# A change to a kernel

A Trainium2 kernel in raw Bass. Each change is traced through the code before it is run; then its result is given, and at the end why.

## The inputs

From the reference program:

~~~python
kernel_name = 'mk_gnn_ffn_d2_gnn_r16_5e4a3f'
~~~

The reference program's inputs, by name, type and shape:

~~~text
x: float32 [3125, 256]
src: int32 [53125]
dst: int32 [53125]
L0_gnn_Wl0: float32 [256, 512]
L0_gnn_bl0: float32 [512]
L0_gnn_Wr0: float32 [256, 512]
L0_gnn_gamma0: float32 [512]
L0_gnn_beta0: float32 [512]
L0_gnn_Wl1: float32 [512, 512]
L0_gnn_bl1: float32 [512]
L0_gnn_Wr1: float32 [512, 512]
L0_gnn_gamma1: float32 [512]
L0_gnn_beta1: float32 [512]
L0_gnn_Wl2: float32 [512, 256]
L0_gnn_bl2: float32 [256]
L0_gnn_Wr2: float32 [512, 256]
L0_gnn_gamma2: float32 [256]
L0_gnn_beta2: float32 [256]
L0_ffn_W_fx: float32 [256, 512]
L0_ffn_b_fx: float32 [512]
L0_ffn_W_x: float32 [256, 512]
L0_ffn_b_x: float32 [512]
L0_ffn_W_slice: float32 [64, 64]
L0_ffn_b_slice: float32 [64]
L0_ffn_W_q: float32 [64, 64]
L0_ffn_W_k: float32 [64, 64]
L0_ffn_W_v: float32 [64, 64]
L0_ffn_W_out: float32 [512, 256]
L0_ffn_b_out: float32 [256]
L0_ffn_temperature: float32 [1, 8, 1, 1]
L1_gnn_W1: float32 [256, 256]
L1_gnn_b1: float32 [256]
L1_gnn_W2: float32 [256, 256]
L1_gnn_b2: float32 [256]
L1_gnn_a: float32 [1]
L1_ffn_Wr: float32 [256, 8]
L1_ffn_br: float32 [8]
L1_ffn_ln_g: float32 [8, 256]
L1_ffn_ln_b: float32 [8, 256]
L1_ffn_W1: float32 [8, 256, 1024]
L1_ffn_b1: float32 [8, 1024]
L1_ffn_W2: float32 [8, 1024, 256]
L1_ffn_b2: float32 [8, 256]
~~~

## The kernel

This version passes the check below. Parts that the changes do not touch are left out, as marked.

~~~python
import concourse.bass as bass
from concourse import mybir
from contextlib import ExitStack, contextmanager
P = 128
N = 3125
EDGES = 53125
F = 256
HID = 512
T = -(-N // P)
TAIL = N - (T - 1) * P
BT = 5
NB = T // BT
BC = BT * P
TURNS = 3
XT = -(-TURNS * BT * BC // (2 * 256))
HB = BC // 2
EC = -(-EDGES // P)
GQ = 8
GE = GQ * P
NG = EC // GQ
RW = 512
# ... lines 22 to 27 stand in the diff
ASIZE = NB * P * AROW
EPS = 1e-5
LN_SCALE = 1024.0
BN_BOUND = 56.0
HEADS, DH, G = 8, 64, 64
EXPERTS, EH = 8, 1024
CAP = 256
CHUNKS = (2 * N + EXPERTS * (CAP - 1)) // CAP
SLOTS = CHUNKS * CAP
CT = CAP // P
SC = SLOTS // P
TR = 4 * P
EK = EH // P
EV = EK + 4
fp32, fp16, i32, u32 = mybir.dt.float32, mybir.dt.float16, mybir.dt.int32, mybir.dt.uint32
ALU, ACT, AX = mybir.AluOpType, mybir.ActivationFunctionType, mybir.AxisListType
class Order:
    def __init__(self, eng, sem):
        self.eng, self.sem, self.base, self.n, self.turn, self.per = eng, sem, 0, 0, None, 0
    def mark(self, ins):
        ins.then_inc(self.sem, 1)
        self.n += 1
    def settle(self):
        if self.turn is None:
            self.eng.wait_ge(self.sem, self.base + self.n)
        else:
            self.eng.wait_ge(self.sem, self.turn * self.per + (self.base + self.n))
# ... lines 55 to 70 left out
def build(nc, x, src, dst, w, out):
    ctx = ExitStack()
    with ctx:
# ... lines 74 to 81 left out
        at_flat = dram("at_counts", (ASIZE + GE, 1), fp16)
        odd_flat = dram("odd_counts", (ASIZE + GE, 1), fp16)
        ad_flat = dram("ad_counts", (ASIZE, 1), fp16)
        at = at_flat[0:ASIZE, :].rearrange("(b p r) a -> p b (r a)", b=NB, p=P)
        odd = odd_flat[0:ASIZE, :].rearrange("(b p r) a -> p b (r a)", b=NB, p=P)
# ... lines 87 to 92 left out
        harena = sb("harena", [P, 12864])
# ... lines 94 to 103 left out
        ident = sb("ident", [P, P])
# ... lines 105 to 124 left out
        h16 = harena[:, :].bitcast(fp16)
        def halves(d):
            return (runs(h16[:, 0:T * d], a=T), runs(h16[:, T * d:2 * T * d], a=T))
        tfeat = tarena[:, 0:4 * T * P].rearrange("p (f n) -> p f n", f=4)
        zeros16 = tarena[:, :].bitcast(fp16)[:, 0:AROW]
        deginv = late[:, :]
        ps = ctx.enter_context(nc.psum_tensor("ps", [P, 8, 512], fp32))
        ps16 = ps[:, :, :].bitcast(fp16)
        turned_rows16 = xrows[:, :, :].rearrange("p t c -> p (t c)").bitcast(fp16)
        odd_chunk = [turned_rows16[:, k * BT * BC:(k + 1) * BT * BC] for k in range(2)]
        turned = [runs(turned_rows16[:, s * BT * BC:(s + 1) * BT * BC], a=BT) for s in range(TURNS)]
        eint = harena[0:ER, 6432:6432 + 3 * RW].bitcast(i32).rearrange("p (a c) -> p a c", a=3)
        eflt = harena[0:ER, 7968:7968 + 4 * RW].rearrange("p (a c) -> p a c", a=4)
        ekeyT = harena[0:ER, 10016:10016 + RW]
        in_block = harena[0:ER, 11300:11300 + NB]
# ... lines 140 to 146 stand in the diff
        weight_ps = ps[:, 4:8, :].rearrange("p k c -> p (k c)")[:, 0:2 * GE - P]
        krow = ring[:, 2752:2752 + LOOK * GE].rearrange("p (a c) -> p a c", a=LOOK)
        ejunk = [late[:, q * GE // 2:(q + 1) * GE // 2].bitcast(fp16) for q in range(6)] + [
            ring[:, 6848 + q * GE // 2:6848 + (q + 1) * GE // 2].bitcast(fp16) for q in range(GQ - 6)]
        ecount = ring[:, 7872:7872 + 4 * GQ].rearrange("p (a c) -> p a c", a=4)
        eshift = ring[:, 7904:7904 + 4 * GQ].rearrange("p (a c) -> p a c", a=4)
        eidx = harena[:, 10600:10600 + EC].bitcast(i32)
        evalue = harena[:, 11016:11016 + EC // 2].bitcast(fp16)
        etrash_i = ring[:, 8000:8000 + GQ].bitcast(i32)
        etrash = ring[:, 8008:8008 + GQ]
        wx_in = tarena[:, 8192:8192 + 2 * HID].rearrange("p (a c) -> p a c", a=2)
        wxT = tarena[0:DH, 9216:9216 + HEADS * F].rearrange("p (h d) -> p h d", h=HEADS)
        wsl = tarena[0:DH, 11264:11264 + G]
        bxT = tarena[0:DH, 11328:11328 + HEADS]
        temp_row = tarena[0:1, 11336:11336 + HEADS]
# ... lines 162 to 217 left out
        ids = harena[0:1, 7760:7760 + CHUNKS].bitcast(i32)
# ... lines 219 to 229 left out
        slot_i, column_i = (harena[:, 9810 + k * 2 * T:9810 + (k + 1) * 2 * T].bitcast(i32) for k in range(2))
# ... lines 231 to 235 left out
        from_row, to_row = (harena[:, 10464 + k * SC:10464 + (k + 1) * SC].bitcast(i32) for k in (3, 4))
        const_i = harena[:, 10784:10784 + P].bitcast(i32)
        node_i = harena[:, 10912:10912 + T].bitcast(i32)
        trash_i = harena[:, 10944:10944 + SC].bitcast(i32)
        total, ends, starts = (harena[:, 9928 + k * EXPERTS:9928 + (k + 1) * EXPERTS] for k in range(3))
        chunks_i = harena[:, 9960:9960 + EXPERTS].bitcast(i32)
        chunk_no_i = harena[0:1, 9968:9968 + CHUNKS].bitcast(i32)
        chunk_no, chunk_of = harena[0:1, 10000:10000 + CHUNKS], harena[0:1, 10032:10032 + CHUNKS]
        passed = harena[0:1, 10064:10064 + CHUNKS * EXPERTS].rearrange("p (c e) -> p c e", c=CHUNKS)
        consts_ready, filled, edges_in, x_in, zero_ready, zeroed = map(sem, (
            "consts_ready", "filled", "edges_in", "x_in", "zero_ready", "zeroed"))
        fold_in, fold_pe, fold_dve = map(sem, ("fold_in", "fold_pe", "fold_dve"))
        keys_dve, key_stored = map(sem, ("keys_dve", "key_stored"))
        krow_in = [sem(f"krow_in{s}") for s in range(LOOK)]
        compared, idx_ready, even_added, odd_added, tables_summed = map(sem, ("compared", "idx_ready", "even_groups_added", "odd_groups_added", "tables_summed"))
# ... lines 251 to 313 left out
        @block.sync
        def _(sp):
            sp.wait_ge(filled, 2)
            cut = (ER - 1) * RW
            for a, e in ((0, src), (1, dst)):
                for p0, p1 in ((0, 96), (96, ER - 1)):
                    sp.dma_start(eint[p0:p1, a, :], e[p0 * RW:p1 * RW].rearrange("(p c) -> p c", c=RW)).then_inc(edges_in, 16)
                sp.dma_start(eint[ER - 1:ER, a, 0:EDGES - cut], e[cut:EDGES].rearrange("(p c) -> p c", p=1)).then_inc(edges_in, 16)
            sp.dma_start(wx_in, w["L0_ffn_W_x"].rearrange("(d p) f -> p d f", p=P)).then_inc(fold_in, 16)
            sp.dma_start(wsl, w["L0_ffn_W_slice"]).then_inc(fold_in, 16)
            sp.dma_start(bxT, w["L0_ffn_b_x"].rearrange("(h c) -> c h", c=DH), allow_slow_non_contiguous=True).then_inc(fold_in, 16)
            sp.dma_start(temp_row, w["L0_ffn_temperature"].rearrange("a h b c -> a (h b c)")).then_inc(fold_in, 16)
            sp.dma_start(bsl_row, w["L0_ffn_b_slice"].rearrange("(a g) -> a g", a=1)).then_inc(fold_in, 16)
            sp.wait_ge(keys_dve, 1)
            sp.dma_start(key_rows.rearrange("(p c) -> p c", c=RW), ekeyT).then_inc(key_stored, 16)
# ... lines 329 to 335 stand in the diff
                for s in range(LOOK):
# ... lines 337 to 343 stand in the diff
                    sp.dma_start(chunk_flat[q], table[:, bass.ds(b, 1), q * BT * BC:(q + 1) * BT * BC].rearrange("p o e -> p (o e)")).then_inc(chunk_in[q], 16)
            for n in range(NB * NB):
                b, q = n // NB, n % NB
                part = slice(q * BT * BC, (q + 1) * BT * BC)
                if q == 0:
                    for k, added in enumerate((even_added, odd_added)):
                        landed = sp.value_load(release[:, k, b:b + 1], min_val=GROUP, max_val=NG * GROUP)
                        sp.nop(nofuse=True)
                        sp.wait_ge(added, landed)
                        sp.nop(nofuse=True)
                sp.wait_ge(chunk_used[q], b + 1)
                if n >= NB:
                    sp.wait_ge(sum_out[(n - NB) % 2], 16 * ((n - NB) // 2 + 1))
                sp.dma_start(chunk_flat[q], at[:, b, part]).then_inc(chunk_in[q], 16)
                if n >= 2:
                    sp.wait_ge(tables_summed, n - 1)
                sp.dma_start(odd_chunk[n % 2], odd[:, b, part]).then_inc(odd_in[n % 2], 16)
            for k in range(2):
                sp.wait_ge(sum_out[k], 16 * len(range(k, NB * NB, 2)))
            for l in range(1, 3):
                with sp.Fori(0, NB) as b:
                    for k in range(PASSES[l]):
                        load_chunks(at, b, b * PASSES[l] + (FIRST[l] + k + 1))
# ... lines 367 to 369 left out
            for c in range(4):
                with sp.Fori(0, NB) as b:
                    load_chunks(at if c % 2 == 0 else ad, b, b + (FIRST[3] + c * NB + 1))
# ... lines 373 to 383 left out
            def load_rows(c, s):
                e = bass.ds(sp.value_load(ids[:, bass.ds(c, 1)], min_val=0, max_val=EXPERTS - 1), 1)
# ... lines 386 to 393 left out
            with sp.Fori(1, CHUNKS // 2) as g:
                for s in range(2):
                    sp.wait_ge(e_gelu, g * (2 * EK) + (s * EK - EK + 1))
                    sp.nop(nofuse=True)
                    e = load_rows(g * 2 + s, s)
                    sp.wait_ge(e_y, g * 2 + (s + 1))
                    sp.nop(nofuse=True)
# ... lines 401 to 407 left out
        def _(pool):
            o = Order(pool, pool_order)
            nc.gpsimd.memset(eint[:, 0:2, :], T * P - 1).then_inc(filled, 1)
            o.mark(nc.gpsimd.iota(row_group_i, pattern=[[0, 1]], base=RW, channel_multiplier=RW))
            nc.gpsimd.memset(xrows[:, T - 1, :], 0.0).then_inc(filled, 1)
            for q in range(NB):
                pool.sem_inc(chunk_used[q], 1)
            o.mark(nc.gpsimd.memset(ident[:, :], 0.0))
            o.mark(nc.gpsimd.memset(tri[:, :], 1.0))
            o.mark(nc.gpsimd.memset(rowmask[:, :], 1.0))
            o.mark(nc.gpsimd.memset(eweight, float(GE + 1)))
            o.mark(nc.gpsimd.memset(ones[:, :], 1.0))
            o.mark(nc.gpsimd.memset(ones16[:, :], 1.0))
            o.mark(nc.gpsimd.iota(const_i, pattern=[[1, P]], base=0, channel_multiplier=0))
            o.mark(nc.gpsimd.iota(node_i, pattern=[[P, T]], base=1, channel_multiplier=1))
            o.mark(nc.gpsimd.iota(trash_i.rearrange("p (a b) -> p a b", b=TR // P), pattern=[[0, SC * P // TR], [P, TR // P]], base=T * P + 1, channel_multiplier=1))
            o.mark(nc.gpsimd.iota(etrash_i, pattern=[[P, GQ]], base=ASIZE, channel_multiplier=1))
            o.settle()
            o.mark(nc.gpsimd.affine_select(out=ident[:, :], in_=ident[:, :], compare_op=ALU.not_equal, fill=1.0, base=0,
                                           pattern=[[-1, P]], channel_multiplier=1))
            o.mark(nc.gpsimd.affine_select(out=tri[:, :], in_=tri[:, :], compare_op=ALU.is_gt, fill=0.0, base=0,
                                           pattern=[[1, P]], channel_multiplier=-1))
            o.mark(nc.gpsimd.affine_select(out=rowmask[:, T - 1:T], in_=rowmask[:, T - 1:T], compare_op=ALU.is_gt, fill=0.0,
                                           base=TAIL, pattern=[[0, 1]], channel_multiplier=-1))
            o.mark(nc.gpsimd.tensor_copy(lane[:, :], const_i))
            o.mark(nc.gpsimd.tensor_copy(node_no[:, :], node_i))
            o.mark(nc.gpsimd.tensor_copy(trash_row[:, :], trash_i))
            o.mark(nc.gpsimd.affine_select(out=eweight, in_=eweight, compare_op=ALU.is_gt, fill=1.0, base=GE - P,
# ... lines 436 to 460 stand in the diff
            pool.dma_start(wl2, w["L0_gnn_Wl1"].rearrange("(d p) f -> p d f", p=P)).then_inc(wl1_in, 16)
            pool.wait_ge(ent[1][5], NB * 8 + 1)
            pool.dma_start(wr3, w["L0_gnn_Wr2"].rearrange("(d p) f -> p d f", p=P)).then_inc(w2_in, 16)
            pool.dma_start(wl3, w["L0_gnn_Wl2"].rearrange("(d p) f -> p d f", p=P)).then_inc(w2_in, 16)
            pool.wait_ge(chunk_used[NB - 1], FIRST[3] + 1)
            pool.wait_ge(agg[2][0], 2 * NB + 2)
            pool.dma_start(wout, w["L0_ffn_W_out"].rearrange("(h c) o -> c h o", c=DH)).then_inc(late_w, 16)
            pool.dma_start(wfx, w["L0_ffn_W_fx"].rearrange("(d p) f -> p d f", p=P)).then_inc(late_w, 16)
            for k, name in enumerate("qkv"):
                pool.dma_start(wqkv[:, k, :], w[f"L0_ffn_W_{name}"]).then_inc(late_w, 16)
            pool.dma_start(bfx, w["L0_ffn_b_fx"].rearrange("(a c) -> a c", a=1)).then_inc(late_w, 16)
            pool.dma_start(bout, w["L0_ffn_b_out"].partition_broadcast(P)).then_inc(late_w, 16)
            for k in range(2):
                pool.dma_start(wconv[k], w[f"L1_gnn_W{k + 1}"].rearrange("(d p) f -> p d f", p=P)).then_inc(late_w, 16)
                pool.dma_start(bconv[k], w[f"L1_gnn_b{k + 1}"].partition_broadcast(P)).then_inc(late_w, 16)
# ... lines 476 to 482 left out
            with pool.Fori(0, NB) as b:
                for i in range(BT):
                    pool.wait_ge(f_sw, b * BT + (i + 1))
                    pool.wait_ge(f_sum, b * BT + (i + 1))
                    pool.nop(nofuse=True)
                    nc.gpsimd.tensor_tensor(weight_sum, weight_sum, sweight[:, i % 3, :], ALU.add).then_inc(f_sum, 1)
            pool.wait_ge(late_w, 16 * 17)
            nc.gpsimd.tensor_tensor(xrows[:, :, :], xrows[:, :, :], bout.unsqueeze(1).to_broadcast([P, T, F]), ALU.add).then_inc(f_bias, 1)
            rows, tps = conv[0:2]
            pool.wait_ge(c_h, NB)
            with pool.Fori(0, NB) as b:
                for i in range(BT):
                    pool.wait_ge(tps, b * BT + (T + i + 1))
                    pool.nop(nofuse=True)
# ... lines 497 to 499 left out
            pool.sem_inc(y_used, 2)
# ... lines 501 to 511 left out
            for c in range(CHUNKS):
# ... lines 513 to 515 left out
                pool.wait_ge(e_y, c + 3)
                for i in range(CT):
                    j = c * CT + i
                    nc.gpsimd.indirect_dma_start(out=x_sum, out_offset=bass.IndirectOffsetOnAxis(ap=to_row[:, j:j + 1], axis=0),
                                                 in_=yrow[c % 2][:, i, :], in_offset=None, compute_op=ALU.add).then_inc(y_added, 16)
                pool.wait_ge(y_added, 16 * CT * (c + 1))
                pool.sem_inc(y_used, 1)
        @block.scalar
        def _(act):
            def wait(s, value):
                act.wait_ge(s, value)
                if not isinstance(value, int):
                    act.nop(nofuse=True)
            for l in range(3):
                act.sem_inc(ent[l][1], 1)
# ... lines 531 to 548 stand in the diff
            def bn_sqrt(k, n):
                wait(ln_var, k)
                nc.scalar.activation(bn_k[:, 1, 0:n], bn_k[:, 0, 0:n], ACT.Sqrt).then_inc(ln_std, 1)
            def products_done(b, fo):
                rps, rdone = ent[0][5:7]
                wait(rps, b * 4 + (fo + 2))
                k = 2 * (fo % 2)
                nc.scalar.activation(two(tfeat[:, fo, nodes(b)]), ps[:, k:k + 2, 0:HB],
                                     ACT.Identity, bias=vec[0][:, 0, fo:fo + 1]).then_inc(rdone, 1)
            def half_nodes(b, h):
                return bass.ds(b * BC + h * HB, HB)
            def half_relu(l, b, h):
                nfo = DIMS[l][1]
                if not isinstance(b, int) or b > 0:
                    wait(ent[l][5], (b - 1) * (2 * nfo) + ((h + 1) * nfo + 1))
# ... lines 564 to 576 left out
            wait(zeroed, 2 * 16 * (NB + 1))
# ... lines 578 to 589 left out
            for n in range(NB * NB):
# ... lines 591 to 594 left out
                act.dma_start(at[:, b, q * BT * BC:(q + 1) * BT * BC], chunk_flat[q]).then_inc(sum_out[n % 2], 16)
# ... lines 596 to 602 left out
            def turn_adjacency(first, end):
                for n in range(first, end):
# ... lines 605 to 607 left out
                    for j in range(BT):
                        t = sb_ * BT + j
                        act.dma_start_transpose(turned[s][:, :, j * P:(j + 1) * P], at[:, db, t * BC:(t + 1) * BC]).then_inc(ad_turned[s], 16)
# ... lines 611 to 614 left out
            for l in (1, 2):
# ... lines 616 to 645 left out
                if l == 1:
                    wait(c_sum, 1)
                    nc.scalar.activation(w3norm, ps[:, 7, 200:201], ACT.Sqrt, scale=float(HID)).then_inc(c_norm, 1)
# ... lines 649 to 655 left out
            act.sem_inc(f_tcp, 1)
            act.sem_inc(f_swc, 2)
            for s in (conv[2], r_tcp, e_gelu):
                act.sem_inc(s, 1)
# ... lines 660 to 682 left out
            nc.scalar.activation(wnorm, ps[:, 7, 200:202], ACT.Sqrt, scale=float(F)).then_inc(c_norm, 1)
            def conv_rows(k):
# ... lines 685 to 688 left out
                def high(t, i):
                    wait(xps, t + (k * T + 1))
                    nc.scalar.activation(conv_halves[0][0][:, bass.ds(t, 1), 0:F], ps[:, 2 + i % 2, 0:F].unsqueeze(1), ACT.Copy, scale=sc[:, 0:1]).then_inc(hi, 1)
                wait(sc_ready, 3 + k)
                three_stages(act.Fori(1, NB), copy, high, nothing)
            for c in range(4):
                if c == 0:
                    wait(c_ones, 2)
                if c % 2 == 0:
                    conv_rows(c // 2)
                    with act.Fori(0, NB) as b:
                        for i in range(BT):
                            wait(c_deg, b * BT + (c // 2 * T + i + 1))
                            nc.scalar.activation(conv_halves[1][0][:, bass.ds(b * BT + i, 1), 0:F], ps[:, i, 0:F].unsqueeze(1),
# ... lines 703 to 722 left out
        def _(dve):
            o = Order(dve, dve_order)
            V = nc.vector
            V.memset(zeros16[:, 0:ZW], 0.0).then_inc(zero_ready, 1)
            for s in (ent[0][2], ent[1][2], ent[2][2], ent[3][1], degdone):
                dve.sem_inc(s, 1)
            for l in range(3):
                dve.sem_inc(agg[l][0], 2)
                dve.sem_inc(agg[l][2], 1)
            def step(ins):
                o.mark(ins)
                o.settle()
            dve.wait_ge(edges_in, 16 * 6)
            step(V.tensor_scalar(eint[:, 2, :], eint[:, 0, :], 7, None, ALU.arith_shift_right))
            o.mark(V.tensor_copy(eflt[:, 0:3, :], eint[:, 0:3, :]))
            o.settle()
            step(V.tensor_scalar(eflt[:, 3, :], eflt[:, 1, :], float(BC), None, ALU.is_ge))
            for k in range(2, NB):
                step(V.scalar_tensor_tensor(out=eflt[:, 3, :], in0=eflt[:, 1, :], scalar=float(k * BC), in1=eflt[:, 3, :], op0=ALU.is_ge, op1=ALU.add))
# ... lines 742 to 753 stand in the diff
            step(V.tensor_scalar(temp_row, temp_row, 0.1, 5.0, ALU.max, ALU.min))
            V.reciprocal(rtemp[0:1, :], temp_row).then_inc(fold_dve, 1)
            dve.wait_ge(fold_pe, 2)
            V.tensor_copy(wxT.rearrange("p h d -> p (h d)"), ps[0:DH, 1:5, :].rearrange("p k c -> p (k c)")).then_inc(fold_dve, 1)
            dve.wait_ge(fold_pe, 3)
            V.tensor_copy(rtemp, ps[:, 7, 0:HEADS]).then_inc(fold_dve, 1)
            dve.wait_ge(fold_pe, 4)
            dve.wait_ge(fold_dve, 3)
            o.mark(V.tensor_tensor(bias_raw.rearrange("p (h g) -> p h g", h=HEADS), ps[0:1, 7, :].rearrange("p (h g) -> p h g", h=HEADS),
                                   bsl_row.unsqueeze(1).to_broadcast([1, HEADS, G]), ALU.add))
            for d in range(2):
                V.tensor_tensor(wxs[:, d, :].rearrange("p (h g) -> p h g", h=HEADS), ps[:, 5 + d, :].rearrange("p (h g) -> p h g", h=HEADS),
                                rtemp.unsqueeze(2).to_broadcast([P, HEADS, G]), ALU.mult).then_inc(fold_dve, 1)
            o.settle()
            o.mark(V.tensor_tensor(slice_bias[:, :].rearrange("p (h g) -> p h g", h=HEADS), bias_raw.rearrange("p (h g) -> p h g", h=HEADS),
                                   rtemp[0:1, :].unsqueeze(2).to_broadcast([1, HEADS, G]), ALU.mult))
            dve.wait_ge(fold_dve, 5)
            step(V.tensor_copy(weight_ps, eweight))
            def norm_variance(tiles):
# ... lines 773 to 777 left out
                o.settle()
# ... lines 779 to 782 left out
            def row_stats(t):
                dve.nop(nofuse=True)
                r = bass.ds(t, 1)
                o.mark(V.bn_stats(ln_st[:, r, :].rearrange("p o s -> p (o s)"), xrows[:, r, :].rearrange("p o c -> p (o c)")))
            def layernorm_stats(k):
                o.settle()
# ... lines 789 to 794 left out
            def half_scale(k, cols):
                V.tensor_reduce(sc[:, 2:3], amax[:, 0:cols], AX.X, ALU.max).then_inc(sc_col, 1)
                dve.wait_ge(sc_row, k)
                step(V.tensor_reduce(sc1[:, 0:1], ps[0:1, 7, 0:P], AX.X, ALU.max))
                step(V.tensor_scalar(sc1[:, 1:2], sc1[:, 0:1], 1e-30, None, ALU.max))
                V.tensor_scalar(sc1[:, 2:3].bitcast(i32), sc1[:, 1:2].bitcast(i32), 0x7F800000, None, ALU.bitwise_and).then_inc(sc_pow, 1)
# ... lines 801 to 803 left out
            def bn_bound(l):
                o.mark(V.scalar_tensor_tensor(out=amax[:, 0:4], in0=vec[l][:, 1, :], scalar=-1.0, in1=vec[l][:, 1, :], op0=ALU.mult, op1=ALU.max))
                o.mark(V.scalar_tensor_tensor(out=amax[:, 4:8], in0=vec[l][:, 2, :], scalar=-1.0, in1=vec[l][:, 2, :], op0=ALU.mult, op1=ALU.max))
                o.settle()
                step(V.scalar_tensor_tensor(out=amax[:, 0:4], in0=amax[:, 0:4], scalar=BN_BOUND, in1=amax[:, 4:8], op0=ALU.mult, op1=ALU.add))
            def block_releases():
                o.mark(V.tensor_copy(row_group, row_group_i))
                for b in range(NB):
                    o.mark(V.scalar_tensor_tensor(out=ejunk[0][0:ER, 0:RW].rearrange("p (a c) -> p a c", a=RQ), in0=eflt[:, 3, :].rearrange("p (a c) -> p a c", a=RQ),
                                                  scalar=float(b), in1=ones[0:ER, :].unsqueeze(1).to_broadcast([ER, RQ, P]), op0=ALU.is_equal, op1=ALU.mult,
                                                  accum_out=in_block[:, b:b + 1]))
                    o.settle()
                step(V.tensor_scalar(in_block, in_block, 0.5, None, ALU.is_ge))
                V.tensor_scalar(in_block, in_block, row_group, None, ALU.mult).then_inc(keys_dve, 1)
                dve.wait_ge(fold_pe, 5)
# ... lines 819 to 831 stand in the diff
                    g = i * LOOK + s
                    for q in range(GQ):
                        key1 = ekey[:, g * GQ + q:g * GQ + q + 1] if first else ekey[:, bass.ds(i * (LOOK * GQ) + s * GQ + q, 1)]
                        ins = V.scalar_tensor_tensor(out=ejunk[q], in0=krow[:, s, :], scalar=key1, in1=weight_ps[:, GE - P - q * P:2 * GE - P - q * P],
                                                     op0=ALU.is_equal, op1=ALU.mult, accum_out=ecount[:, s, q:q + 1])
                    ins.then_inc(compared, 1)
                    four = slice(g * GQ, g * GQ + GQ) if first else bass.ds(i * (LOOK * GQ) + s * GQ, GQ)
                    dve.wait_ge(compared, (s + 1) if first else i * LOOK + (s + 1))
                    step(V.scalar_tensor_tensor(out=eshift[:, s, :], in0=ecount[:, s, :], scalar=float(GE + 1), in1=espare[:, four], op0=ALU.is_ge, op1=ALU.mult))
                    o.mark(V.tensor_scalar(evalue[:, four], ecount[:, s, :], float(GE), None, ALU.min))
                    V.tensor_tensor(eidx[:, four], eshift[:, s, :], ekey[:, four], ALU.add).then_inc(idx_ready, 1)
            edges_of(0, True)
            dve.wait_ge(x_in, 32)
            with o.loop(T, 1) as t:
                row_stats(t)
            layernorm_stats(1)
            o.settle()
# ... lines 849 to 851 left out
            with o.loop_from(1, NB + 1, 2 * LOOK) as i:
# ... lines 853 to 863 left out
            with o.loop_from(NB + 1, NG // LOOK, 2 * LOOK) as i:
                edges_of(i, False)
            for l in range(3):
# ... lines 867 to 872 left out
                def aggregated(b, width):
                    if l == 0:
# ... lines 875 to 877 left out
                        dve.nop(nofuse=True)
# ... lines 879 to 919 left out
                o.settle()
# ... lines 921 to 927 left out
                o.settle()
# ... lines 929 to 972 left out
            dve.sem_inc(f_sub, 1)
            dve.sem_inc(f_x, 1)
            dve.sem_inc(c_read, BT)
            dve.sem_inc(conv[5], 1)
            dve.sem_inc(r_lgc, 1)
            dve.sem_inc(e_y, 2)
# ... lines 979 to 985 left out
            def f_shift(t, i):
# ... lines 987 to 989 left out
                step(V.tensor_reduce(hmax[:, s, :], logit[:, s, :].rearrange(H8, h=HEADS), AX.X, ALU.max))
                V.tensor_tensor(logit[:, s, :].rearrange(H8, h=HEADS), logit[:, s, :].rearrange(H8, h=HEADS),
                                hmax[:, s, :].unsqueeze(2).to_broadcast([P, HEADS, G]), ALU.subtract).then_inc(f_sub, 1)
            def f_softmax(t, i):
                s = i % 3
                dve.wait_ge(f_exp, t + 1)
                step(V.tensor_reduce(hsum[:, s, :], logit[:, s, :].rearrange(H8, h=HEADS), AX.X, ALU.add))
# ... lines 997 to 1000 left out
                V.scalar_tensor_tensor(out=sweight[:, s, :].rearrange(H8, h=HEADS), in0=logit[:, s, :].rearrange(H8, h=HEADS),
                                       scalar=rowmask[:, bass.ds(t, 1)], in1=hrec[:, s, :].unsqueeze(2).to_broadcast([P, HEADS, G]),
# ... lines 1003 to 1020 left out
            step(V.tensor_reduce(hmax[0:DH, 0, :], lg4, AX.X, ALU.max))
            V.tensor_tensor(a4, lg4, hmax[0:DH, 0, :].unsqueeze(2).to_broadcast([DH, HEADS, G]), ALU.subtract).then_inc(f_dve, 1)
            dve.wait_ge(f_act, 1)
            step(V.tensor_reduce(hsum[0:DH, 0, :], a4, AX.X, ALU.add))
            step(V.reciprocal(hrec[0:DH, 0, :], hsum[0:DH, 0, :]))
            V.tensor_tensor(a4, a4, hrec[0:DH, 0, :].unsqueeze(2).to_broadcast([DH, HEADS, G]), ALU.mult).then_inc(f_dve, 1)
# ... lines 1027 to 1058 left out
            def conv_low(k):
                hh, hl = conv_halves[0]
                def low(t, i):
                    dve.wait_ge(conv[4], t + (k * T + 1))
                    V.scalar_tensor_tensor(out=hl[:, bass.ds(t, 1), :], in0=ps[:, 2 + i % 2, 0:F].unsqueeze(1), scalar=sc[:, 0:1],
# ... lines 1064 to 1082 left out
            for c in range(4):
                if c == 2:
                    o.settle()
# ... lines 1086 to 1091 left out
                with o.loop(NB, (BT, 3 * BT + 2, BT)[c]) as b:
                    blk = bass.ds(b * BT, BT)
                    if c % 2 == 0:
                        hh, hl = conv_halves[1]
                        for i in range(BT):
                            edge_degree(b, c, i)
                            dve.nop(nofuse=True)
# ... lines 1099 to 1101 left out
                            V.scalar_tensor_tensor(out=hl[:, t, :], in0=ps[:, i, 0:F].unsqueeze(1), scalar=rdeg[:, i:i + 1], in1=hh[:, t, 0:F],
                                                   op0=ALU.mult, op1=ALU.subtract).then_inc(c_read, 1)
                    else:
# ... lines 1105 to 1108 left out
                        o.mark(V.tensor_reduce(amax[:, blk], rows2[:, blk, :], AX.X, ALU.max, apply_absolute_value=True))
            def block_norm(b, rows, k):
                blk = bass.ds(b * BT, BT)
                dve.nop(nofuse=True)
# ... lines 1113 to 1115 left out
                o.settle()
                norm_variance(blk)
                dve.wait_ge(ln_std, b * 2 + (7 + k))
                dve.nop(nofuse=True)
                step(V.reciprocal(ln_r[:, blk], ln_s[:, blk]))
            def each(ap):
                return ap.unsqueeze(2).to_broadcast([P, BT, EXPERTS])
            def router_picks(t0, n):
# ... lines 1124 to 1126 left out
                dve.nop(nofuse=True)
                V.tensor_copy(here, ps[:, 7, 0:BT * EXPERTS].rearrange("p (t e) -> p t e", t=BT)).then_inc(r_lgc, 1)
                dve.wait_ge(r_lgc, n + 1)
                for top, sel in ((top1[:, blk], sel1[:, blk, :]), (top2[:, blk], sel2[:, blk, :])):
                    step(V.tensor_reduce(top, here, AX.X, ALU.max))
                    step(V.tensor_tensor(pri_b, here, each(top), ALU.is_equal))
                    step(V.tensor_tensor(pri_b, pri_b, rank.unsqueeze(1).to_broadcast([P, BT, EXPERTS]), ALU.mult))
                    step(V.tensor_reduce(first_b, pri_b, AX.X, ALU.max))
# ... lines 1135 to 1138 left out
            def output_block(b):
# ... lines 1140 to 1143 left out
                o.settle()
# ... lines 1145 to 1154 left out
                o.settle()
# ... lines 1156 to 1158 left out
            for e in range(EXPERTS):
                o.mark(V.memset(rank[:, e:e + 1], float(EXPERTS - e)))
            o.settle()
# ... lines 1162 to 1185 left out
            step(V.tensor_scalar(chunks_i, chunks_i, CAP.bit_length() - 1, None, ALU.arith_shift_right))
# ... lines 1187 to 1189 left out
            step(V.tensor_scalar(starts, starts, float(CAP), None, ALU.mult))
            step(V.tensor_tensor(plc, plc, starts.unsqueeze(2).to_broadcast([P, EXPERTS, T]), ALU.add))
            step(V.tensor_tensor(plc, plc, ps[:, 4, 0:T * EXPERTS].rearrange("p (t e) -> p e t", e=EXPERTS), ALU.add))
            step(V.tensor_tensor(passed, chunk_no.unsqueeze(2).to_broadcast([1, CHUNKS, EXPERTS]),
                                 ends[0:1, :].unsqueeze(1).to_broadcast([1, CHUNKS, EXPERTS]), ALU.is_ge))
            step(V.tensor_reduce(chunk_of, passed, AX.X, ALU.add))
            V.tensor_scalar(ids, chunk_of, float(EXPERTS - 1), None, ALU.min).then_inc(r_dve, 1)
            step(V.tensor_scalar(past, rowmask[:, T - 1:T], -float(SLOTS), float(SLOTS), ALU.mult, ALU.add))
            for k, sel in enumerate((sel1, sel2)):
                step(V.tensor_tensor(pri, sel, plc.rearrange("p e t -> p t e"), ALU.mult))
                step(V.tensor_reduce(slot_at[:, k, :], pri, AX.X, ALU.add))
            step(V.tensor_scalar(slot_at[:, :, T - 1], slot_at[:, :, T - 1], past, None, ALU.add))
            step(V.tensor_copy(slot_i, slot_at.rearrange("p k t -> p (k t)")))
            o.mark(V.tensor_scalar(column_i, slot_i, P.bit_length() - 1, None, ALU.arith_shift_right))
            o.settle()
# ... lines 1205 to 1207 left out
            for k in range(2):
                for b in range(NB):
                    tiles, j = slice(b * BT, (b + 1) * BT), slice(k * T + b * BT, k * T + (b + 1) * BT)
                    o.mark(V.tensor_tensor(hot_column[:, j, 1, :], lane[:, 0:SC].unsqueeze(1).to_broadcast([P, BT, SC]),
                                           slot_column[:, j].unsqueeze(2).to_broadcast([P, BT, SC]), ALU.is_equal))
                    V.tensor_tensor(hot_lane[:, j, :], lane[:, :].unsqueeze(1).to_broadcast([P, BT, P]),
                                    slot_lane[:, j].unsqueeze(2).to_broadcast([P, BT, P]), ALU.is_equal).then_inc(r_hot, 1)
                    o.settle()
                    step(V.tensor_tensor(hot_column[:, j, 0, :], hot_column[:, j, 1, :], node_no[:, tiles].unsqueeze(2).to_broadcast([P, BT, SC]), ALU.mult))
                    V.tensor_tensor(hot_column[:, j, 1, :], hot_column[:, j, 1, :], gates[:, k, tiles].unsqueeze(2).to_broadcast([P, BT, SC]), ALU.mult).then_inc(r_hot, 1)
# ... lines 1218 to 1231 left out
            def chunk_out(c, s):
                dve.wait_ge(e_yps, c + 3)
                dve.wait_ge(y_used, c + 1)
                V.tensor_tensor(yrow[s], ps[:, 4 + s, :].rearrange("p (i c) -> p i c", i=CT), b2e[s].unsqueeze(1).to_broadcast([P, CT, F]), ALU.add).then_inc(e_b, 1)
                dve.wait_ge(e_b, c + 1)
                V.tensor_tensor(yrow[s], yrow[s], slot_gate[:, bass.ds(c * CT, CT)].unsqueeze(2).to_broadcast([P, CT, F]), ALU.mult).then_inc(e_y, 1)
# ... lines 1238 to 1240 left out
                chunk_out(g * 2, 0)
                expert_rows(g * 2 + 2, g * 16 + 32, 0)
                chunk_out(g * 2 + 1, 1)
            expert_rows(CHUNKS - 1, CHUNKS // 2 * 16, 1)
            chunk_out(CHUNKS - 2, 0)
            chunk_out(CHUNKS - 1, 1)
        @block.tensor
        def _(pe):
            M = nc.tensor.matmul
            pe.sem_inc(ent[3][2], 1)
            for l in range(3):
                pe.sem_inc(ent[l][3], 1)
                pe.sem_inc(ent[l][5], 1)
            for l in range(3):
                pe.sem_inc(agg[l][1], 1)
# ... lines 1256 to 1265 stand in the diff
                    ins = nc.tensor.transpose(ps[0:DH, 1 + n // 4, (n % 4) * P:(n % 4 + 1) * P], wx_in[:, d, h * DH:(h + 1) * DH], ident[:, :])
            ins.then_inc(fold_pe, 1)
            pe.wait_ge(fold_dve, 1)
            M(ps[:, 7, 0:HEADS], ones[0:1, :], rtemp[0:1, :], start=True, stop=True).then_inc(fold_pe, 1)
            pe.wait_ge(fold_dve, 3)
            for d in range(2):
                for h in range(HEADS):
                    M(ps[:, 5 + d, h * G:(h + 1) * G], wxT[:, h, d * P:(d + 1) * P], wsl, start=True, stop=True)
            for h in range(HEADS):
                ins = M(ps[0:1, 7, h * G:(h + 1) * G], bxT[:, h:h + 1], wsl, start=True, stop=True)
            ins.then_inc(fold_pe, 1)
            def products(b):
                rps, rdone = ent[0][5:7]
                for fo in range(4):
# ... lines 1280 to 1284 left out
                    ins.then_inc(rps, 1)
            def half_products(l, b, h, weights):
                nfo = DIMS[l][1]
                rps, rdone = ent[l][5:7]
                for fo in range(nfo):
                    n = h * nfo + fo
                    pe.wait_ge(rdone, b * (2 * nfo) + (n + 1))
                    for d in range(4):
                        ins = M(ps[:, 4 + n % 4, 0:HB], weights[:, d, fo * P:(fo + 1) * P], feat[:, d, h * HB:(h + 1) * HB], start=(d == 0), stop=(d == 3))
                    ins.then_inc(rps, 1)
            def enter_block(l, b, tile_rows, weights):
                rows, _, lo = ent[l][0:3]
                for h, tiles in ((0, (0, 1)), (1, (2, 3, 4))):
                    pe.wait_ge(rows, b * 8 + (4 * h + 4))
                    for i in tiles:
# ... lines 1300 to 1310 stand in the diff
            with pe.Fori(0, NB) as b:
                pe.wait_ge(rows, b * BT + BT)
                pe.wait_ge(ent[0][6], b * 4 + 1)
                for i in range(BT):
                    for f in range(2):
                        c = i * P
                        ins = nc.tensor.transpose(ps[:, 2 * f + c // 512, c % 512:c % 512 + P], urow[:, i, f * P:(f + 1) * P], ident[:, :])
                ins.then_inc(tps, 1)
                pe.wait_ge(tcopied, b + 2)
                products(b)
            def aggregate(l, b, k, width, at_rows=None):
                n = b * PASSES[l] + (FIRST[l] + k)
                hh, hl = halves(width)
                if l == 0:
                    pe.wait_ge(agg[0][2], b * 4 + 1)
# ... lines 1326 to 1365 left out
            def half_scale(k):
                pe.wait_ge(sc_col, k)
                M(ps[0:1, 7, 0:P], sc[:, 2:3], ident[:, :], start=True, stop=True).then_inc(sc_row, 1)
# ... lines 1369 to 1382 left out
            def turned_rows(i):
                for f in range(4):
                    ins = nc.tensor.transpose(ps[:, i % 4, f * P:(f + 1) * P], feat[:, f, i * P:(i + 1) * P], ident[:, :])
# ... lines 1386 to 1414 left out
            with pe.Fori(0, NB) as b:
                pe.wait_ge(rows, b * 2 + 2)
                for i in range(BT):
                    pe.wait_ge(lo, b * BT + (2 if i == 4 else 1))
                    for f in range(2):
                        ins = nc.tensor.transpose(ps[:, i % 4, f * P:(f + 1) * P], feat[:, f, i * P:(i + 1) * P], ident[:, :])
                    ins.then_inc(tps, 1)
            pe.sem_inc(f_used, BT)
            pe.sem_inc(f_rps, BT)
            pe.sem_inc(conv[1], BT)
            pe.sem_inc(r_tps, BT)
            pe.sem_inc(e_yps, 2)
# ... lines 1427 to 1431 left out
            def f_turn(t, i):
                pe.wait_ge(f_rows, t + 1)
                pe.wait_ge(f_tcp, t + 1)
                for f in range(2):
                    ins = nc.tensor.transpose(ps[:, 7, f * P:(f + 1) * P], urow[:, i, f * P:(f + 1) * P], ident[:, :])
# ... lines 1437 to 1443 left out
            def f_tokens(t, i):
# ... lines 1445 to 1448 left out
                for k in range(4):
                    ins = nc.tensor.transpose(ps[:, 2 + i % 2, k * P:(k + 1) * P], sweight[:, i % 3, k * P:(k + 1) * P], ident[:, :])
# ... lines 1451 to 1477 left out
            for h in range(HEADS):
                ins = nc.tensor.transpose(ps[0:DH, 1, head(h)], att[:, head(h)], ident[0:DH, 0:DH])
# ... lines 1480 to 1497 left out
            def turned(b, i, rows, tps, tcp, base=0):
                pe.wait_ge(rows, b * BT + (base + i + 1))
                pe.wait_ge(tcp, b * BT + (base + max(i - 1, 0) + 1))
                for f in range(2):
                    ins = nc.tensor.transpose(ps[:, i % 2, f * P:(f + 1) * P], urow[:, i, f * P:(f + 1) * P], ident[:, :])
                ins.then_inc(tps, 1)
            def conv_rows(k):
                rows, tps, tcp, xps, _, lo = conv
                def turn(t, i):
                    pe.wait_ge(rows, t + (k * T + 1))
                    pe.wait_ge(tcp, t + (k * T + 2 - before(i)))
                    for f in range(2):
                        ins = nc.tensor.transpose(ps[:, i % 2, f * P:(f + 1) * P], urow[:, i, f * P:(f + 1) * P], ident[:, :])
# ... lines 1511 to 1545 left out
            def route(t0, n):
                for i in range(BT + 1):
                    if i < BT:
                        pe.wait_ge(r_rows, t0 + (i + 1))
                        pe.wait_ge(r_tcp, t0 + (i + 2 - before(i)))
                        for f in range(2):
                            ins = nc.tensor.transpose(ps[:, 5 + i % 2, f * P:(f + 1) * P], urow[:, i, f * P:(f + 1) * P], ident[:, :])
# ... lines 1553 to 1568 left out
            nc.tensor.transpose(ps[:, 6, 0:96], evec_in, ident[0:96, 0:96]).then_inc(r_pe, 1)
            pe.wait_ge(r_rank, NB)
            flat = picked.rearrange("p t e -> p (t e)")
            M(ps[:, 4, 0:T * EXPERTS], tri[:, :], flat, start=True, stop=True)
            M(ps[:, 5, 0:T * EXPERTS], ones[:, :], flat, start=True, stop=True).then_inc(r_pe, 1)
# ... lines 1574 to 1578 left out
            def turn_rows(c, s):
                pe.wait_ge(row_in[s], c)
                for i in range(CT):
                    for d in range(2):
                        ins = nc.tensor.transpose(ps[:, 6 + s, d * CAP + i * P:d * CAP + (i + 1) * P], xin[s][:, i, d * P:(d + 1) * P], ident[:, :])
# ... lines 1584 to 1631 left out
~~~

## The check

Each version is built for the chip and then run in the instruction-level simulator with its race detector on. The run must end, and the outputs must be finite and agree with the reference within bounds. A version can fail by a data race, a semaphore race, a deadlock, NaN or inf, wrong values, a read of memory that it has not written, or a refusal by the build. The simulator fills memory that was never written with NaN and refuses most reads of bytes that still belong to an earlier tile.

## Change 1, to the kernel above

~~~diff
--- before.py
+++ after.py
@@ -22,6 +22,7 @@
 ER = EC * P // RW
 RQ = RW // P
 LOOK = 4
+FIRST_GROUPS = 8
 GROUP = GQ * 16
 AROW = T * BC
 ZW = 2000
@@ -140,7 +141,8 @@
         row_group_i = harena[0:ER, 11310:11311].bitcast(i32)
         row_group = harena[0:ER, 11311:11312]
         last_group = harena[0:NB, 11312:11313]
-        release = harena[0:1, 11320:11320 + 3 * NB].bitcast(i32).rearrange("p (a b) -> p a b", a=3)
+        release = harena[0:1, 11320:11320 + 4 * NB].bitcast(i32).rearrange("p (a b) -> p a b", a=4)
+        row_block, first_block = harena[0:ER, 11313:11314], harena[0:1, 11314:11315]
         ekey = ring[:, 0:EC]
         espare = ring[:, EC:2 * EC]
         eweight = ring[:, 832:832 + 2 * GE - P]
@@ -329,7 +331,6 @@
             sp.wait_ge(key_stored, 16)
             for s in range(LOOK):
                 sp.dma_start(krow[:, s, :], key_rows[s * GE:(s + 1) * GE].partition_broadcast(P)).then_inc(krow_in[s], 16)
-            sp.wait_ge(zeroed, 16 * (NB + 1))
             sp.dma_start(xrows[:, 0:T - 1, :], x[0:(T - 1) * P, :].rearrange("(t p) d -> p t d", p=P)).then_inc(x_in, 16)
             sp.dma_start(xrows[0:TAIL, T - 1, :], x[(T - 1) * P:N, :]).then_inc(x_in, 16)
             with sp.Fori(0, NG // LOOK - 1) as i:
@@ -337,7 +338,7 @@
                     sp.wait_ge(compared, LOOK * i + (s + 1))
                     sp.dma_start(krow[:, s, :], key_rows[bass.ds(i * (LOOK * GE) + (s + LOOK) * GE, GE)].partition_broadcast(P)).then_inc(krow_in[s], 16)
             sp.wait_ge(idx_ready, NG)
-            sp.wait_ge(keys_dve, 5)
+            sp.wait_ge(keys_dve, 6)
             def load_chunks(table, b, done):
                 for q in range(NB):
                     sp.wait_ge(chunk_used[q], done)
@@ -436,25 +437,24 @@
                                            pattern=[[-1, 2 * GE - P]], channel_multiplier=1))
             o.settle()
             nc.gpsimd.tensor_copy(ident16[:, :], ident[:, :]).then_inc(consts_ready, 1)
-            pool.wait_ge(zeroed, 16 * (NB + 1))
             def add_group(g, table, added):
                 pool.wait_ge(idx_ready, g + 1)
+                if g >= 2:
+                    pool.wait_ge(added, g // 2 * GROUP)
                 for c in range(g * GQ, (g + 1) * GQ):
                     nc.gpsimd.indirect_dma_start(
                         out=table, out_offset=bass.IndirectOffsetOnAxis(ap=eidx[:, c:c + 1], axis=0),
                         in_=evalue[:, c:c + 1], in_offset=None, compute_op=ALU.add).then_inc(added, 16)
-            for g in range(LOOK):
+            pool.wait_ge(idx_ready, 1)
+            cleared = pool.value_load(release[:, 3, 0:1], min_val=64, max_val=64 + 32 * (NB - 1))
+            pool.nop(nofuse=True)
+            pool.wait_ge(zeroed, cleared)
+            pool.nop(nofuse=True)
+            for g in range(0, NG, 2):
+                if g == FIRST_GROUPS:
+                    pool.wait_ge(zeroed, 32 * (NB + 1))
                 add_group(g, at_flat, even_added)
-                pool.wait_ge(even_added, (g + 1) * GROUP)
-            pool.wait_ge(zeroed, 2 * 16 * (NB + 1))
-            for g in range(LOOK, NG, 2):
-                pool.wait_ge(even_added, (g + LOOK) // 2 * GROUP)
-                add_group(g, at_flat, even_added)
-                if g > LOOK:
-                    pool.wait_ge(odd_added, (g - LOOK) // 2 * GROUP)
                 add_group(g + 1, odd_flat, odd_added)
-            pool.wait_ge(even_added, (NG + LOOK) // 2 * GROUP)
-            pool.wait_ge(odd_added, (NG - LOOK) // 2 * GROUP)
             pool.wait_ge(ent[0][5], NB * 4 + 1)
             pool.dma_start(wr2, w["L0_gnn_Wr1"].rearrange("(d p) f -> p d f", p=P)).then_inc(wr1_in, 16)
             pool.wait_ge(agg[0][1], NB * 4 + 1)
@@ -531,18 +531,21 @@
                 act.sem_inc(ent[l][4], 1)
                 act.sem_inc(ent[l][6], 1 if l == 0 else 4)
             act.wait_ge(zero_ready, 1)
-            for b in range(NB):
-                act.dma_start(at[:, b, :].rearrange("p (k c) -> p k c", c=ZW), zeros16[:, 0:ZW].unsqueeze(1).to_broadcast([P, AROW // ZW, ZW])).then_inc(zeroed, 16)
-            act.dma_start(at_flat[ASIZE:ASIZE + GE, :].rearrange("(p n) a -> p (n a)", p=P), zeros16[:, 0:GE // P]).then_inc(zeroed, 16)
+            def clear(table, b):
+                act.dma_start(table[:, b, :].rearrange("p (k c) -> p k c", c=ZW), zeros16[:, 0:ZW].unsqueeze(1).to_broadcast([P, AROW // ZW, ZW])).then_inc(zeroed, 16)
+            for flat in (at_flat, odd_flat):
+                act.dma_start(flat[ASIZE:ASIZE + GE, :].rearrange("(p n) a -> p (n a)", p=P), zeros16[:, 0:GE // P]).then_inc(zeroed, 16)
+            clear(at, 0)
+            clear(odd, 0)
             for l in range(3):
                 for k, name in enumerate(("bl", "gamma", "beta")):
                     act.dma_start(vec[l][:, k, 0:DIMS[l][1]], w[f"L0_gnn_{name}{l}"].rearrange("(f p) -> p f", p=P), allow_slow_non_contiguous=True).then_inc(w0_in, 16)
             act.dma_start(wr2[:, 0:2, :], w["L0_gnn_Wr0"].rearrange("(d p) f -> p d f", p=P)).then_inc(w0_in, 16)
             act.dma_start(wl2[:, 0:2, :], w["L0_gnn_Wl0"].rearrange("(d p) f -> p d f", p=P)).then_inc(w0_in, 16)
-            act.wait_ge(zeroed, 16 * (NB + 1))
-            for b in range(NB):
-                act.dma_start(odd[:, b, :].rearrange("p (k c) -> p k c", c=ZW), zeros16[:, 0:ZW].unsqueeze(1).to_broadcast([P, AROW // ZW, ZW])).then_inc(zeroed, 16)
-            act.dma_start(odd_flat[ASIZE:ASIZE + GE, :].rearrange("(p n) a -> p (n a)", p=P), zeros16[:, 0:GE // P]).then_inc(zeroed, 16)
+            for b in range(1, NB):
+                act.wait_ge(zeroed, 32 * (b + 1))
+                clear(at, b)
+                clear(odd, b)
             def ln_sqrt(k):
                 wait(ln_var, k)
                 nc.scalar.activation(ln_s[:, :], ln_r[:, :], ACT.Sqrt).then_inc(ln_std, 1)
@@ -742,12 +745,17 @@
             step(V.tensor_scalar(ekeyT, eflt[:, 0, :], float(AROW), None, ALU.mult))
             step(V.scalar_tensor_tensor(out=ekeyT, in0=eflt[:, 2, :], scalar=float(BC - P * AROW), in1=ekeyT, op0=ALU.mult, op1=ALU.add))
             step(V.scalar_tensor_tensor(out=ekeyT, in0=eflt[:, 3, :], scalar=float(P * AROW - BC), in1=ekeyT, op0=ALU.mult, op1=ALU.add))
+            o.mark(V.tensor_reduce(row_block, eflt[:, 3, :], AX.X, ALU.max))
             V.tensor_tensor(ekeyT, ekeyT, eflt[:, 1, :], ALU.add).then_inc(keys_dve, 1)
+            o.settle()
+            dve.sem_inc(keys_dve, 1)
             dve.wait_ge(consts_ready, 1)
             step(V.tensor_copy(etrash, etrash_i))
             dve.wait_ge(fold_pe, 1)
+            step(V.tensor_reduce(first_block, ps[0:1, 1, 0:2 * FIRST_GROUPS], AX.X, ALU.max))
+            step(V.tensor_scalar(release[:, 3, 0:1], first_block, 32.0, 64.0, ALU.mult, ALU.add))
             V.tensor_copy(ekey.rearrange("p (r a) -> p a r", a=RQ), ps[:, 0, 0:EC].rearrange("p (a r) -> p a r", a=RQ)).then_inc(keys_dve, 1)
-            dve.wait_ge(keys_dve, 2)
+            dve.wait_ge(keys_dve, 3)
             o.mark(V.tensor_tensor(espare.rearrange("p (g q) -> p g q", q=GQ), etrash.unsqueeze(1).to_broadcast([P, NG, GQ]),
                                    ekey.rearrange("p (g q) -> p g q", q=GQ), ALU.subtract))
             dve.wait_ge(fold_in, 16 * 5)
@@ -819,13 +827,12 @@
                 V.tensor_reduce(last_group, ps[0:NB, 0, 0:ER], AX.X, ALU.max).then_inc(keys_dve, 1)
                 dve.wait_ge(fold_pe, 6)
                 groups, odd_groups = release[:, 2, :], release[:, 1, :]
-                step(V.tensor_scalar(groups, ps[0:1, 0, P:P + NB], float(GE - RW), float((LOOK + 2) * GE), ALU.add, ALU.max))
+                step(V.tensor_scalar(groups, ps[0:1, 0, P:P + NB], float(GE - RW), float(2 * GE), ALU.add, ALU.max))
                 step(V.tensor_scalar(groups, groups, GE.bit_length() - 1, None, ALU.arith_shift_right))
-                step(V.tensor_scalar(odd_groups, groups, -LOOK, None, ALU.add))
-                step(V.tensor_scalar(odd_groups, odd_groups, 1, None, ALU.arith_shift_right))
+                step(V.tensor_scalar(odd_groups, groups, 1, None, ALU.arith_shift_right))
                 step(V.tensor_tensor(release[:, 0, :], groups, odd_groups, ALU.subtract))
                 V.tensor_scalar(release[:, 0:2, :], release[:, 0:2, :], GROUP, None, ALU.mult).then_inc(keys_dve, 1)
-                dve.wait_ge(keys_dve, 5)
+                dve.wait_ge(keys_dve, 6)
             def edges_of(i, first):
                 for s in range(LOOK):
                     dve.wait_ge(krow_in[s], 16 * (i + 1) if first else i * 16 + 16)
@@ -1256,10 +1263,12 @@
             pe.wait_ge(consts_ready, 1)
             pe.wait_ge(keys_dve, 1)
             for q in range(RQ):
-                ins = nc.tensor.transpose(ps[:, 0, q * ER:(q + 1) * ER], ekeyT[:, q * P:(q + 1) * P], ident[0:ER, 0:ER])
+                nc.tensor.transpose(ps[:, 0, q * ER:(q + 1) * ER], ekeyT[:, q * P:(q + 1) * P], ident[0:ER, 0:ER])
+            pe.wait_ge(keys_dve, 2)
+            ins = nc.tensor.transpose(ps[0:1, 1, 0:ER], row_block, ident[0:ER, 0:ER])
             ins.then_inc(fold_pe, 1)
             pe.wait_ge(fold_in, 16 * 5)
-            pe.wait_ge(keys_dve, 2)
+            pe.wait_ge(keys_dve, 3)
             for h in range(HEADS):
                 for d in range(2):
                     n = 2 * h + d
@@ -1300,11 +1309,11 @@
                         pe.wait_ge(lo, b * BT + (2 if i == 4 else 1))
                         tile_rows(i)
                     half_products(l, b, h, weights)
-            pe.wait_ge(keys_dve, 3)
+            pe.wait_ge(keys_dve, 4)
             nc.tensor.transpose(ps[0:NB, 0, 0:ER], in_block, ident[0:ER, 0:ER]).then_inc(fold_pe, 1)
-            pe.wait_ge(keys_dve, 4)
+            pe.wait_ge(keys_dve, 5)
             M(ps[0:1, 0, P:P + NB], last_group, ident[0:NB, 0:NB], start=True, stop=True).then_inc(fold_pe, 1)
-            pe.wait_ge(keys_dve, 5)
+            pe.wait_ge(keys_dve, 6)
             rows, hi, lo, tps, tcopied, rps, rdone = ent[0]
             pe.wait_ge(w0_in, 16 * 11)
             pe.wait_ge(fold_dve, 5)
~~~

### Trace

1. Hunks in order.
- Constants: `FIRST_GROUPS = 8`.
- Layout: `release` grows from 15 to 20 int32 columns (harena 11320:11340). `row_block` is column 11313 and `first_block` is column 11314.
- sync: drops `wait_ge(zeroed, ...)` before the x load; `keys_dve` 5 becomes 6.
- gpsimd: groups alternate at/odd from group 0. The start is gated by `value_load(release[:, 3, 0:1])`, and group 8 by `zeroed` 192. The final waits are removed.
- - scalar: clears pads first, then at/odd block by block, each block after the first gated on `zeroed`.
- vector: adds `row_block` reduce, `dve.sem_inc(keys_dve, 1)`, `first_block`, `release[:, 3, 0:1]`; the release arithmetic changes.
- tensor: adds a transpose into bank 1; `keys_dve` waits shift by one.

2. Layout. Constants: T=25, BC=640, EC=416, ER=104, NG=52, AROW=16000. `in_block` is 11300:11305, `row_group_i` 11310, `row_group` 11311, `last_group` 11312, then 11313, 11314, and `release` 11320:11340. `evalue` ends at 11224. No printed view collides. Views in left-out lines cannot be checked.

3. Clearing counts. Pads give 2×16 = 32; `clear(at, 0)` and `clear(odd, 0)` bring 64. For b=1 the wait is 64, for b=2 it is 96, for b=4 it is 160; the end is 192. Can a threshold be met by the wrong DMAs? The four first DMAs must all finish for 64, and each later pair is issued only after the previous total. So 64+32b means blocks 0..b of both tables. `wait(zeroed, 2 * 16 * (NB + 1))` is 192 and still precedes scalar's later work. This closes.

4. The gate. `release[:, 3, 0:1]` = 32·max block + 64, from rows 0..15, and 16·512 = 8192 keys are groups 0..7. Block k gives 64+32k, at most 192, the stated maximum. Does gpsimd read it too early? Both writers are inside `step`, and vector reaches the first `.then_inc(idx_ready, 1)` later; `pool.wait_ge(idx_ready, 1)` precedes the load. Closed.

5. Adds against clears. Groups 0..7 touch only blocks up to that maximum, or pads at `ASIZE` and above, cleared in the first 64. Group 8 waits for 192. The passing code already loads block b of `at` while later groups add to the same flat table, so real addresses decide there. No overlapping bytes remain unordered.

6. Adds against adds. g=2 waits `even_added` 128, g=3 waits `odd_added` 128, g=50 waits 25·128. Each table takes one group at a time. The Trainium skill's DMA page says concurrent accumulates to the same bytes lose writes, and these waits keep the groups apart. Within a group, duplicates go to `etrash` as before.

7. Release counts. For a block whose last row is p, `last_group` holds 512(p+1); adding 512 and shifting by 10 gives the group count. The floor 2·1024 gives 2 groups, so odd = 1, even = 1, both 128 and equal to `min_val=GROUP`. For 52 groups, both are 26·128 = 3328. Row 103 holds filled destination 3199, in block 4, so sync's last load waits for all groups. That covers the removed final gpsimd waits.

8. Removed sync wait. The x load writes xrows; `zeros16` lies in tarena, and `filled` 2 was awaited earlier for the xrows memset. Nothing printed depends on the removed order.

9. Bank 1. Tensor writes `ps[0:1, 1, 0:ER]` and raises `fold_pe` to 1. Vector reads 16 columns in a `step`, then the `ekey` copy raises `keys_dve`. Tensor's next bank-1 writes follow `pe.wait_ge(keys_dve, 3)`. Ordered, provided each count of `keys_dve` means what it names.

10. The meaning of `keys_dve`. The lines are:
`o.mark(V.tensor_reduce(row_block, ...))`
`V.tensor_tensor(ekeyT, ekeyT, eflt[:, 1, :], ALU.add).then_inc(keys_dve, 1)`
`o.settle()`
`dve.sem_inc(keys_dve, 1)`
Intended: 1 = ekeyT ready, 2 = row_block ready too. What does `settle` wait for? `wait_ge(self.sem, self.base + self.n)` on the order semaphore, where `n` counts marked instructions only. The reduce is marked; the add is not, since its increment goes to `keys_dve`. So the wait is met when the reduce ends, with the add still to run or in flight behind it.

11. Can the bare increment overtake the add? The Trainium skill's PSUM page says semaphore operations are sequencer-only instructions, executed without waiting for earlier engine instructions to complete, so a trailing increment is not a completion signal. Schedule: the reduce completes, the order semaphore meets the wait, the add starts on [104, 512], `sem_inc` fires. `keys_dve` becomes 1 from `sem_inc`, while ekeyT is only partly written.

12. Who waits at 1? `sp.wait_ge(keys_dve, 1)` followed by the DMA of `ekeyT` to `key_rows`, and `pe.wait_ge(keys_dve, 1)` followed by transposes of `ekeyT`. Either of two unordered increments can meet both. Does any line between order them? Between the add and `sem_inc` stands only `o.settle()`, which step 10 showed does not cover the add. The wait at 2 is sound, since both increments must have come and the reduce was settled.

13. Other `keys_dve` waits. 3 is the `ekey` copy, 4 `in_block`, 5 `last_group`, 6 the release product; tensor, sync and vector use these numbers. The earlier two counts are both in by then through tensor's wait at 2 and `fold_pe`. Only value 1 is ambiguous. Other printed bare increments, such as `dve.sem_inc(agg[l][0], 2)`, are initial credits or, like `pool.sem_inc(y_used, 1)`, follow a wait for the work they announce.

14. Weighing. Addresses, clear counts, parity of groups and PSUM reuse all close. The open fault is that value 1 of `keys_dve` can come from `dve.sem_inc` rather than from the ekeyT add, and the same slip leaves ekeyT's readers unordered with its writer. The semaphore ambiguity is the root and would be met first. The remaining doubt is whether the simulator orders a sequencer increment behind earlier work of its engine. The forecast is a semaphore race on `keys_dve`.

Verdict before the run: it fails with a semaphore race (chance of passing: 30 in 100).

### Result

The version failed with a semaphore race.

~~~text
SemaphoreRace: SP (I-65) waits for semaphore $109 keys_dve >= 1, which can be met by DVE (I-4588) (incremented it to 1) and also by DVE (I-4590) (incremented it to 2): on hardware the wait may pass after either.
~~~

## Trying a fix

Steps 10 to 12 found it: DVE I-4588 is likely the `ekeyT` add and I-4590 `dve.sem_inc(keys_dve, 1)`. SP I-65 waits for `keys_dve` >= 1. A repair must order the bare increment after the add's own, since `o.settle()` covers only the reduce.

~~~diff
--- before.py
+++ after.py
@@ -749,4 +749,5 @@
             V.tensor_tensor(ekeyT, ekeyT, eflt[:, 1, :], ALU.add).then_inc(keys_dve, 1)
             o.settle()
+            dve.wait_ge(keys_dve, 1)
             dve.sem_inc(keys_dve, 1)
             dve.wait_ge(consts_ready, 1)
~~~

Vector now raises `keys_dve` to 2 only after the add has raised it to 1, so the waits at 1 mean that `ekeyT` is written. The settled reduce keeps 2 sound, and no count changes. Vector's wait is met by its own earlier add, so it adds no deadlock. The remaining risk is a second fault behind this one, in the dynamic `zeroed` gate, the dropped final waits or a left-out view that overlaps the new columns. Chance of passing: 84 in 100.

The patched version passed the check.

The run confirms that the check, race detector included, accepts the added `dve.wait_ge(keys_dve, 1)`; the patched version was not run on a chip. The patch cures the fault, because the bare increment now follows the add's own. The sentence that a repair "must" order the bare increment after the add's own is too strict: counting the reduce on another semaphore would also leave those waits one source. The change is kept whole, and no printed line shows another place to mend. `likely` in the cause marks the reading of the instruction numbers.

## Why change 1 failed

The deciding rule is that an increment which a wait did not count, but which can meet it in place of one counted, is safe only when it is ordered after that wait or after the increments counted. Before the change the add's increment was the sole source of value 1: the next one, on the `ekey` copy, followed `dve.wait_ge(fold_pe, 1)`, and tensor raised `fold_pe` after its own wait at 1.

A chip could be harmed: by the PSUM page of the Trainium skill a semaphore operation does not await completion of earlier engine work, so the DMA to `key_rows` and the transposes could take unfinished `ekeyT` (not run).

The trace in hindsight. Steps 10 to 12 decided it: the settled count excludes the add, so `sem_inc` may supply value 1, and the sync wait named there is the one in the message. The recount agrees: clears reach 64, 96, 128, 160 and 192; the gate is at most 192; 52 groups give 26·128 = 3328 per table. Step 14's doubt, whether the simulator orders a sequencer increment behind earlier engine work, is settled: it names both increments as able to meet the wait. Step 2 left views in unseen lines open, and the message says nothing of them. The patched version keeps the new layout, clearing gate and group split, so together they pass the simulator; the chip is not thereby settled.

To carry over. When a bare `sem_inc` is added after an instruction that increments the same semaphore, check that the bare increment is ordered after that instruction's completion, or after every wait that counts only the earlier increment. `settle` alone does not give the first when that instruction stands behind the last one that `mark` counted.
